# A change to a kernel

A Trainium2 kernel in raw Bass. Each change is traced through the code before it is run; then its result is given, and at the end why.

## The inputs

From the reference program:

~~~python
kernel_name = 'mk_conv_preact_d4_conv_nchw16_r4_758e38'
~~~

The reference program's inputs, by name, type and shape:

~~~text
x: float32 [8, 16, 128, 128]
L0_conv_weights: float32 [16, 16, 3, 3]
L0_conv_biases: float32 [16]
L2_conv_weight: float32 [16, 16, 3, 3]
L3_conv_K: float32 [3, 3, 16, 16]
~~~

## The kernel

This version passes the check below. Parts that the changes do not touch are left out, as marked.

~~~python
import concourse.bass as bass
import numpy as np
from concourse import mybir
from contextlib import ExitStack
B, C, H, W = 8, 16, 128, 128
G = 8
GC = C // G
EPS = 1e-5
TAPS = 3
WIN = 8
OUT_ROWS = WIN - TAPS + 1
NBLK = -(-H // OUT_ROWS)
LAST_ROW = H + 1 - WIN
OP = OUT_ROWS * C
FULL = (NBLK - 1) * OUT_ROWS
SPLIT_G = [(0, 4), (4, 4), (8, 4), (12, 4), (16, 4), (20, 2)]
NG = len(SPLIT_G)
WN = TAPS * OP
NMAT = 4
ROUNDS = C // (2 * NMAT)
NCHK = C // NMAT
STEPS = 5
K_IDENT = 0
K_SEL = K_IDENT + 128
K_RES = K_SEL + 128
K_TAP = K_RES + WN
K_HOT = K_TAP + TAPS * OUT_ROWS
K_EDGE = K_HOT + G
K_SHARE = K_EDGE + 4
K_ALL = K_SHARE + 4
def window_row(k):
    return OUT_ROWS * k - 1 if k < NBLK - 1 else LAST_ROW
# ... lines 33 to 35 left out
    row, ch = q // C, q % C
# ... lines 37 to 60 left out
    return c
def at(per, b, n=0):
    return b * per + n
def wait(eng, sem, value):
    if isinstance(value, int) and value <= 0:
        return
    eng.wait_ge(sem, value)
def build(nc, x, w0, b0, w2, w3, consts, y, rows_dram):
    f32, f32r = mybir.dt.float32, mybir.dt.float32r
    ALU, ACT, AX = mybir.AluOpType, mybir.ActivationFunctionType, mybir.AxisListType
    ctx = ExitStack()
    with ctx:
        def sb(name, shape, dt=f32):
            return ctx.enter_context(nc.sbuf_tensor(name, shape, dt))
        def pb(name, shape):
            return ctx.enter_context(nc.psum_tensor(name, shape, f32))
        def sem(name):
            return ctx.enter_context(nc.semaphore(name))
# ... lines 79 to 123 left out
            def __init__(self, name, own, host):
                self.name, self.base = name, own.base
                self.win, self.d, self.out, self.w, self.scaled = host.win, host.d, host.out, host.w, host.scaled
                self.col = sb(f"col_{name}", [128, 16])
                self.mv = sb(f"mv_{name}", [128, 2, 2])
                self.bn = sb(f"bn_{name}", [128, NBLK // 3 + 1, 6])
                self.s_stat, self.s_sum, self.s_ve, self.s_sd = own.s_stat, own.s_sum, own.s_ve, own.s_sd
                self.s_fix, self.s_w, self.s_dh, self.s_dl = own.s_fix, own.s_w, own.s_dh, own.s_dl
                self.s_acc, self.s_out, self.s_chain = own.s_acc, own.s_out, own.s_chain
        cA, cC = Conv("A", w0), Conv("C", w2)
        cD = Conv("D", w3, cA.d)
        cA1 = Lodger("A1", cA, cC)
        s_pad = sem("pad_C_ready")
# ... lines 137 to 139 left out
        DN = sb("DN", [H, C, W])
# ... lines 141 to 145 left out
        R = [[sb(f"R{s}{j}", [128, NMAT, 128]) for j in range(2)] for s in range(2)]
        V = [sb(f"V{ch}", [128, NMAT, 128]) for ch in range(NCHK)]
        U = [sb(f"U{ch}", [128, NMAT, 128]) for ch in range(NCHK)]
        sums = sb("sums", [128, 2, C])
        top = sb("top", [2 * C, 1])
        diag = sb("diag", [2 * C, 2 * C])
        norms = sb("norms", [128, C])
        scl = sb("scl", [128, 4, C])
        conv_ps = [pb(f"conv_ps{i}", [128, 4, W]) for i in range(2)]
        R_ps = [pb(f"R_ps{s}", [128, NMAT, 128]) for s in range(2)]
        V_ps = [pb(f"V_ps{s}", [128, NMAT, 128]) for s in range(2)]
        win_ps = pb("win_ps", [128, 512])
# ... lines 158 to 192 left out
        SP_X, POOL_X = (0, 1, 2, 5), (3, 4)
        SP_ROWS, POOL_ROWS = (0, 2, 3, 5), (1, 4)
        SP_Y, POOL_Y = (0, 2, 4, 5), (1, 3)
        def windows_of(groups):
            return sum(SPLIT_G[g][1] for g in groups)
# ... lines 198 to 203 left out
        def x1_moved(b):
            return at(16 * n_x1, b, -16 * n_x1_pool * (1 if isinstance(b, int) and b == 1 else 2))
        def load_x(eng, b, g):
# ... lines 207 to 209 left out
            if second:
                eng.wait_ge(s_zero, 2)
            else:
                wait(eng, cA.s_dl, at(NG, b - 1, g + 1))
            k0, kn = SPLIT_G[g]
            for k in range(k0, k0 + kn):
# ... lines 216 to 220 left out
        def rows_from_windows(eng, b, g, done=s_x1, first=0):
            if g == first:
                wait(eng, s_keep, at(1, b))
                wait(eng, s_U, at(NCHK, b - 1, 2))
            eng.wait_ge(cA.s_out, at(NG, b, g + 1))
            k0, kn = SPLIT_G[g]
            out = (cA1 if isinstance(b, int) and b == 1 else cA).out
            for k in range(k0, k0 + kn):
# ... lines 229 to 231 left out
                else:
                    first_row = FULL - (LAST_ROW + 1)
                    eng.dma_start(x1[FULL:H, :, :], out[first_row * C:OP, k, :]).then_inc(s_x1, 16)
        def store_x2(sp, b, ch):
            if ch == 0:
                wait(sp, cC.s_win, at(16 * n_x2, b))
            sp.wait_ge(s_x2, at(NCHK, b, ch + 1))
            cs = slice(NMAT * ch, NMAT * (ch + 1))
            sp.dma_start(rows_dram[1:H + 1, cs, :], x2[:, cs, :]).then_inc(s_xs, 16)
        def store_x2_edges(sp, b):
            sp.wait_ge(s_x2, at(NCHK, b, NCHK))
            sp.dma_start(rows_dram[0:1, :, :], x2[H - 1:H, :, :]).then_inc(s_xs, 16)
            sp.dma_start(rows_dram[H + 1:H + 2, :, :], x2[0:1, :, :]).then_inc(s_xs, 16)
        def load_x2(sp, b, g):
            if g == 0:
                wait(sp, cC.s_dl, at(NG, b))
                if isinstance(b, int) and b == 0:
                    sp.wait_ge(cA.s_dl, 2 * NG)
                sp.wait_ge(s_xs, at(16 * n_xs, b, 16 * n_xs))
            k0, kn = SPLIT_G[g]
            regular = min(kn, NBLK - 1 - k0)
            def windows(first_row, n):
                return bass.AP(tensor=rows_dram.tensor, offset=rows_dram.offset + first_row * C * W,
                               ap=[[W, WIN * C], [OUT_ROWS * C * W, n], [1, W]])
            sp.dma_start(cC.win[:, k0:k0 + regular, :], windows(OUT_ROWS * k0, regular)).then_inc(cC.s_win, 16)
            if regular < kn:
                sp.dma_start(cC.win[:, NBLK - 1:NBLK, :], windows(LAST_ROW + 1, 1)).then_inc(cC.s_win, 16)
        def windows_from_windows(sp, b):
            sp.wait_ge(cC.s_out, at(NG, b, NG))
            wait(sp, cD.s_dl, at(NG, b))
            o, w, last = cC.out, cD.win, NBLK - 1
            above = window_row(last) - OUT_ROWS * (last - 1)
            below = OUT_ROWS * last - (LAST_ROW + 1)
            sp.dma_start(w[C:C + OP, :, :], o[:, :, :]).then_inc(cD.s_win, 16)
            sp.dma_start(w[0:C, 1:last, :], o[OP - C:OP, 0:last - 1, :]).then_inc(cD.s_win, 16)
            sp.dma_start(w[0:C, last, :], o[above * C:(above + 1) * C, last - 1, :]).then_inc(cD.s_win, 16)
            sp.dma_start(w[(WIN - 1) * C:, 0:last - 1, :], o[0:C, 1:last, :]).then_inc(cD.s_win, 16)
            sp.dma_start(w[(WIN - 1) * C:, last - 1, :], o[below * C:(below + 1) * C, last, :])\
                .then_inc(cD.s_win, 16)
        TAIL = [(k0, k1, min(k1 // SPLIT_G[0][1] + 1, NG)) for k0, k1 in ((0, 9), (9, 18), (18, NBLK))]
        n_tail = [3, 3, 5]
        def windows_from_windows_last(sp):
            o, w, last = cC.out, cD.win, NBLK - 1
            wait(sp, cD.s_dl, at(NG, B - 1))
            for (k0, k1, groups), s in zip(TAIL, s_tail):
                sp.wait_ge(cC.s_out, at(NG, B - 1, groups))
                sp.dma_start(w[C:C + OP, k0:k1, :], o[:, k0:k1, :]).then_inc(s, 16)
                a0, a1 = max(k0, 1), min(k1, last)
                sp.dma_start(w[0:C, a0:a1, :], o[OP - C:OP, a0 - 1:a1 - 1, :]).then_inc(s, 16)
                b1 = min(k1, last - 1)
                sp.dma_start(w[(WIN - 1) * C:, k0:b1, :], o[0:C, k0 + 1:b1 + 1, :]).then_inc(s, 16)
            above = window_row(last) - OUT_ROWS * (last - 1)
            below = OUT_ROWS * last - (LAST_ROW + 1)
            sp.dma_start(w[0:C, last, :], o[above * C:(above + 1) * C, last - 1, :]).then_inc(s_tail[-1], 16)
            sp.dma_start(w[(WIN - 1) * C:, last - 1, :], o[below * C:(below + 1) * C, last, :])\
                .then_inc(s_tail[-1], 16)
        def store_y(sp, b, groups=range(NG), done=None):
            done = done or s_y
            def rows(lo, hi):
                return y[bass.ds(b, 1), :, lo:hi, :].rearrange("b c h w -> (b h) c w")
            wait(sp, s_ycol, at(1, b, 1))
            if 0 in groups:
                sp.dma_start(rows(H - 1, H), cC.out[OP - C:OP, NBLK - 1, :]).then_inc(s_yrow, 16)
            for g in groups:
                k0, kn = SPLIT_G[g]
                wait(sp, cD.s_out, at(NG, b, g + 1))
                for k in reversed(range(k0, k0 + kn)):
                    if k < NBLK - 1:
                        sp.dma_start(rows(OUT_ROWS * k, OUT_ROWS * (k + 1)), cD.out[:, k, :]).then_inc(done, 16)
                    else:
                        first = FULL - (LAST_ROW + 1)
                        sp.dma_start(rows(FULL, H - 1), cD.out[first * C:OP - C, k, :]).then_inc(done, 16)
        def newton(dve, link, inv, ve, sd, t1, t2):
            link(dve.reciprocal(t1, sd))
            link(dve.tensor_tensor(t2, t1, t1, ALU.mult))
            link(dve.tensor_tensor(t2, t2, ve, ALU.mult))
            link(dve.tensor_scalar(t2, t2, -0.5, 1.5, ALU.mult, ALU.add))
            link(dve.tensor_tensor(inv, t1, t2, ALU.mult))
        class Chain:
            def __init__(self, eng, s, per, b, done=0):
                self.eng, self.s, self.per, self.b, self.n = eng, s, per, b, done
            def __call__(self, ins):
                self.n += 1
                ins.then_inc(self.s, 1)
                self.eng.wait_ge(self.s, at(self.per, self.b, self.n))
        MEAN, NEG, VE, SD, T1, T2, INV, OUTB, DEV, ADD, SPARE, PART, SUM = 0, 1, 2, 3, 4, 5, 6, 7, 8, 10, 12, 13, 14
        def col(c, j, n=1, rows=128):
            return c.col[0:rows, j:j + n]
        NWIN_1, NWIN_2, NWIN_3 = 3, 8, 5
        NWIN = NWIN_1 + NWIN_2 + NWIN_3 + 2
        def is_tail(c, b):
            return c is cD and isinstance(b, int) and b == B - 1
        def shares(dve, link, c, b, main, last):
            rows, j = (OP, 2) if is_tail(c, b) else (128, 0)
            link(dve.tensor_tensor(col(c, PART, rows=rows), last, share[0:rows, j + 1:j + 2], ALU.mult))
            dve.scalar_tensor_tensor(col(c, SUM, rows=rows), main, share[0:rows, j:j + 1],
                                     col(c, PART, rows=rows), ALU.mult, ALU.add).then_inc(c.s_stat, 1)
        def win_stats_1(dve, c, b, *parts):
# ... lines 330 to 332 left out
            for part in parts:
# ... lines 334 to 339 left out
                    dve.wait_ge(c.s_win, at(16 * n, turn, 16 * n))
                for j in (range(3), range(3, 6), range(6, last))[part]:
                    if tail:
                        dve.wait_ge(cC.s_out, at(NG, b, (3 * j + 2) // SPLIT_G[0][1] + 1))
                    dve.bn_stats(c.bn[0:rows, j, :], src[:, 3 * j:3 * j + 3, :])
                if part == 2:
                    link = Chain(dve, c.s_chain, NWIN, b)
                    link(dve.bn_stats(c.bn[0:rows, last, :], src[:, NBLK - 1, :]))
                    dve.memset(col(c, SPARE), 0.0)
                    dve.bn_aggr(c.mv[0:rows, 0, :], c.bn[0:rows, 0:last, :])
# ... lines 350 to 380 left out
        def last_window(dve, c):
            return dve.tensor_scalar(c.win[:, NBLK - 1, :], c.win[:, NBLK - 1, :], edge_keep[:, 1:2],
                                     col(c, ADD + 1), ALU.mult, ALU.add)
        def win_stats_3(dve, c, b):
            link = Chain(dve, c.s_chain, NWIN, b, NWIN_1 + NWIN_2)
            dve.wait_ge(c.s_sum, at(2, b, 2))
            dve.tensor_scalar(col(c, VE), win_ps[:, 1:2], EPS, None, ALU.add).then_inc(c.s_ve, 1)
            dve.wait_ge(c.s_sd, at(1, b, 1))
            newton(dve, link, col(c, INV), col(c, VE), col(c, SD), col(c, T1), col(c, T2))
        def win_weights(dve, c, b):
            conv_weights(dve, Chain(dve, c.s_chain, NWIN, b, NWIN - 2), c, b, col(c, INV))
        def conv_weights(dve, link, c, b, inv):
            if c is not cA1:
                wait(dve, c.s_acc, at(NG, b))
            if c is cC and isinstance(b, int) and b == 0:
                dve.wait_ge(cA.s_acc, 2 * NG)
            link(dve.scalar_tensor_tensor(c.scaled[:, :], c.base[:, :], inv, residual, ALU.mult, ALU.add))
            link(dve.tensor_copy(c.w[:, 0, :], c.scaled[:, :]))
            dve.tensor_tensor(c.w[:, 1, :], c.scaled[:, :], c.w[:, 0, :].bitcast(f32), ALU.subtract)\
                .then_inc(c.s_w, 1)
        def low_parts(dve, c, b, g):
            k0, kn = SPLIT_G[g]
            dve.wait_ge(c.s_dh, at(NG, b, g + 1))
            dve.scalar_tensor_tensor(c.d[:, 1, k0:k0 + kn, 1:W + 1], c.win[:, k0:k0 + kn, :], col(c, MEAN),
                                     c.d[:, 0, k0:k0 + kn, 1:W + 1].bitcast(f32),
                                     ALU.subtract, ALU.subtract).then_inc(c.s_dl, 1)
        def high_parts(act, c, b, g):
            k0, kn = SPLIT_G[g]
            if c is cD:
                if isinstance(b, int) and b + 2 >= B:
                    act.wait_ge(cA.s_acc, at(NG, B))
                else:
                    act.wait_ge(cA.s_acc, at(NG, b + 2, g + 1))
            if is_tail(c, b) and g == 2:
                act.wait_ge(s_tail[1], 16 * n_tail[1])
            if is_tail(c, b) and g == 4:
                act.wait_ge(s_tail[2], 16 * n_tail[2])
            if is_tail(c, b) and g == 5:
                act.wait_ge(s_last, 1)
            if g == 0:
                act.wait_ge(c.s_fix, at(1, b, 1))
                if c is not cA1:
                    wait(act, c.s_acc, at(NG, b))
                if c is cC and isinstance(b, int) and b == 0:
                    act.wait_ge(cA.s_acc, 2 * NG)
                if c is cA:
                    wait(act, cD.s_acc, at(NG, b - 2))
                if c is cC:
                    act.wait_ge(c.s_win, at(16 * n_x2, b, 16 * n_x2))
            act.activation(c.d[:, 0, k0:k0 + kn, 1:W + 1], c.win[:, k0:k0 + kn, :], ACT.Identity,
                           bias=col(c, NEG)).then_inc(c.s_dh, 1)
        def win_mean(pe, c, b):
            rows = OP if is_tail(c, b) else 128
            pe.wait_ge(c.s_stat, at(2, b, 1))
            pe.matmul(win_ps[:, 0:1], same_group[0:rows, :], col(c, SUM, rows=rows), start=True, stop=True)\
                .then_inc(c.s_sum, 1)
        def win_var(pe, c, b):
            rows = OP if is_tail(c, b) else 128
            pe.wait_ge(c.s_stat, at(2, b, 2))
            pe.matmul(win_ps[:, 1:2], same_group[0:rows, :], col(c, SUM, rows=rows), start=True, stop=True)\
                .then_inc(c.s_sum, 1)
        NROW = 4 + 5
        def row_stats_1(dve, rows, s_bn, half):
            for g in range(half * G // 2, (half + 1) * G // 2):
                ins = dve.bn_stats(st[:, g, :], rows[:, GC * g:GC * (g + 1), :])
            if half == 1:
                ins.then_inc(s_bn, 1)
        def row_stats_2(dve, link, s_bn, s_sum, t, b):
            mean = t[:, 0, :]
            halves = st[:, :, :].rearrange("p g (a t) -> p (g a) t", t=3)
            dve.wait_ge(s_bn, at(2, b, 1))
            dve.wait_ge(s_sum, at(2, b, 1))
            link(dve.tensor_reduce(mean, row_ps[:, 0:2 * G].rearrange("p (g a) -> p g a", a=2), AX.X, ALU.add))
            d, sq = dev[:, 0, :], dev[:, 1, :]
            link(dve.tensor_tensor(d.rearrange("p (g a) -> p g a", a=2),
                                   halves[:, :, 1].rearrange("p (g a) -> p g a", a=2),
                                   mean.unsqueeze(2).broadcast_to([128, G, 2]), ALU.subtract))
            link(dve.scalar_tensor_tensor(sq, d, float(GC * W // 2), d, ALU.mult, ALU.mult))
            dve.tensor_tensor(sq, sq, halves[:, :, 2], ALU.add).then_inc(s_bn, 1)
        def row_stats_3(dve, link, s_sum, s_ve, t, b):
            dve.wait_ge(s_sum, at(2, b, 2))
            link(dve.tensor_reduce(t[:, 4, :], row_ps[:, 2 * G:4 * G].rearrange("p (g a) -> p g a", a=2),
                                   AX.X, ALU.add))
            dve.tensor_scalar(t[:, 2, :], t[:, 4, :], EPS, None, ALU.add).then_inc(s_ve, 1)
        def row_stats_4(dve, link, s_sd, t, b):
            dve.wait_ge(s_sd, at(1, b, 1))
            newton(dve, link, t[:, 1, :], t[:, 2, :], t[:, 3, :], t[:, 4, :], t[:, 5, :])
        def row_mean(pe, s_bn, s_sum, b):
            pe.wait_ge(s_bn, at(2, b, 1))
            pe.matmul(row_ps[:, 0:2 * G], ones_mean[:, :],
                      st[:, :, :].rearrange("p g (a t) -> p (g a) t", t=3)[:, :, 1],
                      start=True, stop=True).then_inc(s_sum, 1)
        def row_var(pe, s_bn, s_sum, b):
            pe.wait_ge(s_bn, at(2, b, 2))
            pe.matmul(row_ps[:, 2 * G:4 * G], ones_var[:, :], dev[:, 1, :], start=True, stop=True)\
                .then_inc(s_sum, 1)
        def conv_group(pe, c, b, g, prev, beside=False):
            k0, kn = SPLIT_G[g]
            if g == 0:
                pe.wait_ge(c.s_w, at(1, b, 1))
            pe.wait_ge(c.s_dl, at(NG, b, g + 1))
            if c is cC:
                pe.wait_ge(s_pad, at(NG, b, g + 1))
            if beside and g < 2:
                pe.wait_ge(s_V0, at(NCHK, b + 1, 2 + g + 1))
            elif g >= 2:
                pe.wait_ge(c.s_out, at(NG, b, g - 1))
            elif prev is not None:
                pe.wait_ge(prev[0].s_out, at(NG, prev[1], NG - 1 + g))
            n = 0
            for dx in range(TAPS):
                for wp, dp in ((0, 0), (0, 1), (1, 0)):
                    ins = pe.matmul(conv_ps[g % 2][0:OP, 0:kn, :], c.w[:, wp, dx * OP:(dx + 1) * OP],
                                    c.d[:, dp, k0:k0 + kn, dx:dx + W], start=n == 0, stop=n == 8)
                    n += 1
            ins.then_inc(c.s_acc, 1)
        def conv_out(act, c, b, g):
            k0, kn = SPLIT_G[g]
            act.wait_ge(c.s_acc, at(NG, b, g + 1))
            if g == 0:
                if c is cA and not (isinstance(b, int) and b == 0):
                    act.wait_ge(s_x1, x1_moved(b))
                if c is cC and isinstance(b, int) and b == 0:
                    act.wait_ge(s_x1, x1_moved(2))
                    act.wait_ge(s_x1_pool, 2 * 16 * n_x1_pool)
                if c is cC:
                    wait(act, cD.s_win, at(16 * n_x3, b))
                    wait(act, s_ycol, at(1, b))
                    wait(act, s_yrow, at(16, b))
                if c is cD:
                    wait(act, s_y, at(16 * n_y, b))
            wn = W - 1 if c is cD else W
            act.activation(c.out[:, k0:k0 + kn, 0:wn], conv_ps[g % 2][0:OP, 0:kn, 0:wn], ACT.Identity,
                           bias=col(c, OUTB, rows=OP)).then_inc(c.s_out, 1)
        def copy_column(pool, out, in_):
            p, *n = out.shape
            ones = ones_all[0:p, 0:int(np.prod(n))]
            if len(n) == 3:
                ones = ones.rearrange("p (a k o) -> p a k o", a=n[0], o=1)
            else:
                ones = ones.unsqueeze(2)
            return pool.tensor_tensor(out, in_, ones, ALU.mult)
        def y_column(pool, i):
            pool.wait_ge(cC.s_out, at(NG, i, NG))
            wait(pool, s_y, at(16 * n_y, i))
            copy_column(pool, cD.out[:, :, W - 1:W], cC.out[:, :, W - 1:W]).then_inc(s_ycol, 1)
        per_R = NCHK * (STEPS - 1)
        per_V = NCHK * (STEPS - 1)
        per_Vp = NCHK * STEPS
        T_ps = [V_ps[0], V_ps[1], conv_ps[0], conv_ps[1]]
        def n_R(r, k, s):
            return 2 * (STEPS - 1) * r + 2 * k + s + 1
        def n_Vp(r, k, s):
            return 2 * STEPS * r + 2 * k + s + 1
# ... lines 535 to 553 left out
        def pe_gram(pe, b, ch):
            s = ch % 2
            if ch >= 2:
                pe.wait_ge(s_R, at(per_R, b, n_R(0, STEPS - 2, s)))
            for m in range(NMAT):
                ins = pe.matmul(R_ps[s][:, m, :], DN[:, NMAT * ch + m, :], DN[:, NMAT * ch + m, :],
                                start=True, stop=True)
            ins.then_inc(s_Gr, 1)
        def pe_norms(pe, b, prev, nxt):
            wait(pe, s_x2, at(NCHK, b))
            for ch in range(NCHK):
                if ch == NCHK - 1:
                    pe_gram(pe, b, 0)
                pe.wait_ge(s_DN, at(NCHK, b, ch + 1))
                if ch >= 2:
                    if isinstance(b, int) and b < 2:
                        pe.wait_ge(cA.s_out, at(NG, 1, NG + ch - 3))
                    else:
                        pe.wait_ge(cD.s_out, at(NG, b - 2, NG + ch - 3))
                for m in range(NMAT):
                    ins = pe.transpose(T_ps[ch][:, m, :], DN[:, NMAT * ch + m, :], ident)
                ins.then_inc(s_T, 1)
            pe_gram(pe, b, 1)
            for g in range(NG):
                if nxt and prev and g == 1:
                    win_mean(pe, cA, b + 1)
                if prev:
                    conv_group(pe, cC, b - 1, g, None, True)
                if g == 2:
                    pe.wait_ge(s_abs, at(1, b, 1))
                    pe.transpose(row_ps[0:2 * C, 128:256], sums[:, :, :].rearrange("p a c -> p (a c)"), ident)\
                        .then_inc(s_nT, 1)
                if g == 3:
                    pe.wait_ge(s_dg, at(1, b, 1))
                    pe.matmul(row_ps[:, 256:256 + 2 * C], ones_all[0:2 * C, :], diag[:, :],
                              start=True, stop=True).then_inc(s_nB, 1)
        def pe_step(pe, b, r, k):
            for s in range(2):
                ch = 2 * r + s
                Rk = R[s][(k + r) % 2]
                if k == 0:
                    pe.wait_ge(s_R0, at(NCHK, b, ch + 1))
                    pe.wait_ge(s_V0, at(NCHK, b, ch + 1))
                    if r > 0:
                        pe.wait_ge(s_x2, at(NCHK, b, ch - 1))
                else:
                    pe.wait_ge(s_R, at(per_R, b, n_R(r, k - 1, s)))
                if k < STEPS - 1:
                    for m in range(NMAT):
                        ins = pe.matmul(R_ps[s][:, m, :], Rk[:, m, :], Rk[:, m, :], start=True, stop=True)
                    ins.then_inc(s_Rp, 1)
                elif r + 1 < ROUNDS:
                    pe_gram(pe, b, ch + 2)
                if k > 0:
                    pe.wait_ge(s_V, at(per_V, b, n_R(r, k - 1, s)))
                for m in range(NMAT):
                    ins = pe.matmul(V_ps[s][:, m, :], Rk[:, m, :], V[ch][:, m, :], start=True, stop=True)
                ins.then_inc(s_Vp, 1)
        def pe_cycle(pe, i, prev, nxt, nxt2):
            pe_norms(pe, i, prev, nxt)
            if nxt and prev:
                win_var(pe, cA, i + 1)
            for k in range(STEPS):
                pe_step(pe, i, 0, k)
            for g in range(NG):
                if prev and nxt:
                    conv_group(pe, cA, i + 1, g, (cC, i - 1))
                if prev and nxt and g == 2:
                    win_mean(pe, cD, i - 1)
                if prev and nxt and g == 4:
                    win_var(pe, cD, i - 1)
            for k in range(STEPS):
                pe_step(pe, i, 1, k)
# ... lines 627 to 631 left out
                    row_mean(pe, sB_bn, sB_sum, i + 1)
            if nxt:
                row_var(pe, sB_bn, sB_sum, i + 1)
            for g in range(NG):
                if prev:
                    conv_group(pe, cD, i - 1, g, (cA, i + 1) if nxt else (cC, i - 1))
                if g == 2:
                    row_mean(pe, sC_bn, sC_sum, i)
                if g == 3:
                    row_var(pe, sC_bn, sC_sum, i)
        def pe_end(pe):
            i = B - 1
            for g in range(NG):
                conv_group(pe, cC, i, g, (cD, i - 1))
            win_mean(pe, cD, i)
            win_var(pe, cD, i)
            for g in range(NG):
                conv_group(pe, cD, i, g, (cC, i))
        def act_sqrt(act, s_ve, s_sd, out, in_, b):
            act.wait_ge(s_ve, at(1, b, 1))
            act.activation(out, in_, ACT.Sqrt).then_inc(s_sd, 1)
        def act_norms(act, b, prev, nxt):
            for ch in range(NCHK):
                act.wait_ge(s_T, at(NCHK, b, ch + 1))
                act.activation(V[ch][:, :, :], T_ps[ch][:, :, :], ACT.Copy).then_inc(s_V0, 1)
            for g in range(NG):
                if prev and g < 2:
                    high_parts(act, cC, b - 1, 2 + 2 * g)
                    high_parts(act, cC, b - 1, 3 + 2 * g)
                if prev:
                    conv_out(act, cC, b - 1, g)
                if nxt and prev and g >= 3:
                    high_parts(act, cA, b + 1, g - 3)
        def act_step(act, b, r, k, s):
            act.wait_ge(s_Rp, at(per_R, b, n_R(r, k, s)))
            if k > 0:
                act.wait_ge(s_Vp, at(per_Vp, b, n_Vp(r, k - 1, s)))
            act.activation(R[s][(k + 1 + r) % 2][:, :, :], R_ps[s][:, :, :], ACT.Copy).then_inc(s_R, 1)
        def win_sqrt(act, c, b):
            act_sqrt(act, c.s_ve, c.s_sd, col(c, SD), col(c, VE), b)
        def keep_x1(act, b):
            wait(act, s_xs, at(16 * n_xs, b))
            c1 = NMAT * NCHK // 2
            act.activation(x2[:, c1:C, :], x1[:, c1:C, :], ACT.Copy).then_inc(s_keep, 1)
        def act_cycle(act, i, prev, nxt, nxt2):
# ... lines 677 to 685 left out
                    high_parts(act, cA, i + 1, 5)
                if k == 2:
                    keep_x1(act, i)
            for g in range(NG):
                if nxt and prev:
                    conv_out(act, cA, i + 1, g)
                if nxt and prev and g == 4:
                    win_sqrt(act, cD, i - 1)
            for k in range(STEPS - 1):
                act_step(act, i, 1, k, 0)
# ... lines 696 to 699 left out
                    if k >= 1:
                        high_parts(act, cD, i - 1, 2 * k - 2)
                        high_parts(act, cD, i - 1, 2 * k - 1)
            for g in range(NG):
                if prev:
                    conv_out(act, cD, i - 1, g)
                if nxt and g == 0:
                    act_sqrt(act, sB_ve, sB_sd, tB[:, 3, :], tB[:, 2, :], i + 1)
                if g == 3:
                    act_sqrt(act, sC_ve, sC_sd, tC[:, 3, :], tC[:, 2, :], i)
            high_parts(act, cC, i, 0)
            high_parts(act, cC, i, 1)
        def act_end(act):
            i = B - 1
            for g in range(2, NG):
                high_parts(act, cC, i, g)
            for g in range(NG):
                conv_out(act, cC, i, g)
            win_sqrt(act, cD, i)
            for g in range(NG):
                high_parts(act, cD, i, g)
            for g in range(NG):
                conv_out(act, cD, i, g)
        NROW_B = NROW + 1
        perB = NROW_B + 5
# ... lines 725 to 758 left out
        def dve_R0(dve, b, ch):
            s = ch % 2
            dve.wait_ge(s_Gr, at(NCHK, b, ch + 1))
            if ch >= 2:
                dve.wait_ge(s_Vp, at(per_Vp, b, n_Vp(0, STEPS - 2, s)))
            for m in range(NMAT):
                ins = dve.scalar_tensor_tensor(R[s][ch // 2][:, m, :], R_ps[s][:, m, :],
                                               scl[:, 1, NMAT * ch + m:NMAT * ch + m + 1], ident,
                                               ALU.mult, ALU.subtract)
            ins.then_inc(s_R0, 1)
# ... lines 769 to 789 left out
        def dve_rows_C_mean(dve, link, b):
            row_stats_2(dve, link, sC_bn, sC_sum, tC, b)
            link(dve.tensor_tensor(pick[:, 0, :], tC[:, 0, :], onehot, ALU.mult))
            link(dve.tensor_reduce(col(cC, MEAN), pick[:, 0, :], AX.X, ALU.add))
            dve.tensor_scalar(col(cC, NEG), col(cC, MEAN), -1.0, None, ALU.mult).then_inc(cC.s_fix, 1)
            link(dve.tensor_copy(col(cC, OUTB), col(cC, MEAN)))
        def dve_rows_C_weights(dve, link, b):
            row_stats_4(dve, link, sC_sd, tC, b)
            link(dve.tensor_tensor(pick[:, 1, :], tC[:, 1, :], onehot, ALU.mult))
            link(dve.tensor_reduce(col(cC, INV), pick[:, 1, :], AX.X, ALU.add))
            conv_weights(dve, link, cC, b, col(cC, INV))
            assert link.n == perRC, link.n
        def dve_rows_B_end(dve, link, b):
            row_stats_4(dve, link, sB_sd, tB, b)
            link(dve.tensor_tensor(tB[:, 4, :], tB[:, 2, :], tB[:, 1, :], ALU.mult))
            assert link.n == NROW_B, link.n
# ... lines 806 to 917 left out
        def pool_DN(pool, b):
            pool.wait_ge(sB_bn, at(2, b, 2))
            wait(pool, s_Gr, at(NCHK, b))
            for ch in range(NCHK):
                gs = slice(ch * NMAT // GC, (ch + 1) * NMAT // GC)
                pool.tensor_tensor(
                    DN[:, NMAT * ch:NMAT * (ch + 1), :].rearrange("p (g a) w -> p g (a w)", a=GC),
                    x1[:, NMAT * ch:NMAT * (ch + 1), :].rearrange("p (g a) w -> p g (a w)", a=GC),
                    tB[:, 0, gs].unsqueeze(2).broadcast_to([128, NMAT // GC, GC * W]),
                    ALU.subtract).then_inc(s_DN, 1)
        def pool_pads(pool, b, *groups):
            for g in groups:
                k0, kn = SPLIT_G[g]
                pool.wait_ge(cC.s_dl, at(NG, b, g + 1))
                d = cC.d[:, :, k0:k0 + kn, :]
                copy_column(pool, d[:, :, :, 0:1], d[:, :, :, W:W + 1].bitcast(f32))
                copy_column(pool, d[:, :, :, W + 1:W + 2], d[:, :, :, 1:2].bitcast(f32)).then_inc(s_pad, 1)
        def pool_add(pool, b, ch):
            pool.wait_ge(s_V, at(per_V, b, n_R(ch // 2, STEPS - 2, ch % 2)))
            if ch == 2:
                pool.wait_ge(s_keep, at(1, b, 1))
            kept = x1 if ch < 2 else x2
            pool.tensor_tensor(U[ch][:, :, :], V[ch][:, :, :], kept[:, NMAT * ch:NMAT * (ch + 1), :],
                               ALU.add).then_inc(s_U, 1)
# ... lines 942 to 964 left out
        def cycles(eng, cycle):
            cycle(eng, 0, False, True, True)
            cycle(eng, 1, True, True, True)
            with eng.Fori(2, B - 2) as i:
                cycle(eng, i, True, True, True)
            cycle(eng, B - 2, True, True, False)
            cycle(eng, B - 1, True, False, False)
        def load_taps(sp, c):
            sp.dma_start(c.compact[:, :, :, :].rearrange("p y x c -> p (y x c)"),
                         bass.AP(tensor=c.weights.tensor, offset=c.weights.offset,
                                 ap=[[0, WIN], [TAPS * TAPS * C, C], [1, TAPS * TAPS * C]]))\
                .then_inc(s_wld if c is cA else s_wrest, 16)
# ... lines 977 to 1022 left out
        def _(act):
            win_sqrt(act, cA, 0)
            for g in range(NG):
                high_parts(act, cA, 0, g)
            for g in range(NG):
                conv_out(act, cA, 0, g)
                if g == 3:
                    win_sqrt(act, cA1, 1)
                    high_parts(act, cA1, 1, 0)
                    high_parts(act, cA1, 1, 1)
                if g == 4:
                    high_parts(act, cA1, 1, 2)
            for g in range(3, NG):
                high_parts(act, cA1, 1, g)
            for g in range(NG):
                conv_out(act, cA1, 1, g)
                if g == 5:
                    act_sqrt(act, sB_ve, sB_sd, tB[:, 3, :], tB[:, 2, :], 0)
            cycles(act, act_cycle)
            act_end(act)
# ... lines 1043 to 1077 left out
        def _(pe):
            pe.wait_ge(s_cst, 16)
            pe.wait_ge(s_init, 3 + 2 * 2)
            win_mean(pe, cA, 0)
            win_var(pe, cA, 0)
            for g in range(NG):
                conv_group(pe, cA, 0, g, None)
                if g == 2:
                    win_mean(pe, cA1, 1)
                if g == 3:
                    win_var(pe, cA1, 1)
            for g in range(NG):
                conv_group(pe, cA1, 1, g, (cA, 0))
                if g == 3:
                    row_mean(pe, sB_bn, sB_sum, 0)
            row_var(pe, sB_bn, sB_sum, 0)
            cycles(pe, pe_cycle)
            pe_end(pe)
def kernel(x, L0_conv_weights, L0_conv_biases, L2_conv_weight, L3_conv_K):
    import concourse.bacc as bacc
    from concourse.bass_utils import run_bass_kernel_spmd
    def taps(w):
        return np.ascontiguousarray(w)
# ... lines 1101 to 1109 left out
    args = [nc.dram_tensor(n, a.shape, mybir.dt.from_np(a.dtype), kind="ExternalInput").ap()
            for n, a in arrays.items()]
    y = nc.dram_tensor("y", (B, C, H, W), mybir.dt.float32, kind="ExternalOutput").ap()
    rows_dram = nc.dram_tensor("rows_dram", (H + 2, C, W), mybir.dt.float32, kind="Internal").ap()
# ... lines 1114 to 1117 left out
~~~

## The check

Each version is built for the chip and then run in the instruction-level simulator with its race detector on. The run must end, and the outputs must be finite and agree with the reference within bounds. A version can fail by a data race, a semaphore race, a deadlock, NaN or inf, wrong values, a read of memory that it has not written, or a refusal by the build. The simulator fills memory that was never written with NaN and refuses most reads of bytes that still belong to an earlier tile. The race detector takes semaphore waits and drains, with what follows from them, as order. Queue order serves between TensorE's matmuls and transposes, except in the row-tile case below; on another engine it does not order a compute instruction's write after an earlier compute instruction's read, whatever the distance. It also counts as data races, when nothing orders them, two engines on one PSUM bank and 32-partition quadrant, reads included; two matmuls from different row tiles of one tiling mode into one bank and quadrant; and two Pool instructions in which different Q7 cores both read or both write the same 16 partitions, the cores being counted from each operand's start partition. A wait on an engine's compute instruction covers its earlier compute instructions. Most reads of SBUF or PSUM bytes last written under another tensor's name are refused, padding included.

## Change 1, to the kernel above

~~~diff
--- before.py
+++ after.py
@@ -15,6 +15,10 @@
 FULL = (NBLK - 1) * OUT_ROWS
 SPLIT_G = [(0, 4), (4, 4), (8, 4), (12, 4), (16, 4), (20, 2)]
 NG = len(SPLIT_G)
+CONV_ROWS = 3
+CONV_G = [(k, min(CONV_ROWS, NBLK - k)) for k in range(0, NBLK, CONV_ROWS)]
+CG = len(CONV_G)
+PITCH = W + 2
 WN = TAPS * OP
 NMAT = 4
 ROUNDS = C // (2 * NMAT)
@@ -61,6 +65,11 @@
     return c
 def at(per, b, n=0):
     return b * per + n
+def convs_of(g):
+    return -(-(SPLIT_G[g][0] + SPLIT_G[g][1]) // CONV_ROWS)
+def split_of(j):
+    last_row = CONV_G[j][0] + CONV_G[j][1] - 1
+    return last_row // SPLIT_G[0][1]
 def wait(eng, sem, value):
     if isinstance(value, int) and value <= 0:
         return
@@ -151,7 +160,7 @@
         diag = sb("diag", [2 * C, 2 * C])
         norms = sb("norms", [128, C])
         scl = sb("scl", [128, 4, C])
-        conv_ps = [pb(f"conv_ps{i}", [128, 4, W]) for i in range(2)]
+        conv_ps = [pb(f"conv_ps{i}", [128, 512]) for i in range(2)]
         R_ps = [pb(f"R_ps{s}", [128, NMAT, 128]) for s in range(2)]
         V_ps = [pb(f"V_ps{s}", [128, NMAT, 128]) for s in range(2)]
         win_ps = pb("win_ps", [128, 512])
@@ -222,7 +231,7 @@
             if g == first:
                 wait(eng, s_keep, at(1, b))
                 wait(eng, s_U, at(NCHK, b - 1, 2))
-            eng.wait_ge(cA.s_out, at(NG, b, g + 1))
+            eng.wait_ge(cA.s_out, at(CG, b, convs_of(g)))
             k0, kn = SPLIT_G[g]
             out = (cA1 if isinstance(b, int) and b == 1 else cA).out
             for k in range(k0, k0 + kn):
@@ -257,8 +266,8 @@
             if regular < kn:
                 sp.dma_start(cC.win[:, NBLK - 1:NBLK, :], windows(LAST_ROW + 1, 1)).then_inc(cC.s_win, 16)
         def windows_from_windows(sp, b):
-            sp.wait_ge(cC.s_out, at(NG, b, NG))
-            wait(sp, cD.s_dl, at(NG, b))
+            sp.wait_ge(cC.s_out, at(CG, b, CG))
+            wait(sp, cD.s_acc, at(CG, b))
             o, w, last = cC.out, cD.win, NBLK - 1
             above = window_row(last) - OUT_ROWS * (last - 1)
             below = OUT_ROWS * last - (LAST_ROW + 1)
@@ -268,13 +277,13 @@
             sp.dma_start(w[(WIN - 1) * C:, 0:last - 1, :], o[0:C, 1:last, :]).then_inc(cD.s_win, 16)
             sp.dma_start(w[(WIN - 1) * C:, last - 1, :], o[below * C:(below + 1) * C, last, :])\
                 .then_inc(cD.s_win, 16)
-        TAIL = [(k0, k1, min(k1 // SPLIT_G[0][1] + 1, NG)) for k0, k1 in ((0, 9), (9, 18), (18, NBLK))]
+        TAIL = [(k0, k1, min(k1 // CONV_ROWS + 1, CG)) for k0, k1 in ((0, 9), (9, 18), (18, NBLK))]
         n_tail = [3, 3, 5]
         def windows_from_windows_last(sp):
             o, w, last = cC.out, cD.win, NBLK - 1
             wait(sp, cD.s_dl, at(NG, B - 1))
             for (k0, k1, groups), s in zip(TAIL, s_tail):
-                sp.wait_ge(cC.s_out, at(NG, B - 1, groups))
+                sp.wait_ge(cC.s_out, at(CG, B - 1, groups))
                 sp.dma_start(w[C:C + OP, k0:k1, :], o[:, k0:k1, :]).then_inc(s, 16)
                 a0, a1 = max(k0, 1), min(k1, last)
                 sp.dma_start(w[0:C, a0:a1, :], o[OP - C:OP, a0 - 1:a1 - 1, :]).then_inc(s, 16)
@@ -294,7 +303,7 @@
                 sp.dma_start(rows(H - 1, H), cC.out[OP - C:OP, NBLK - 1, :]).then_inc(s_yrow, 16)
             for g in groups:
                 k0, kn = SPLIT_G[g]
-                wait(sp, cD.s_out, at(NG, b, g + 1))
+                wait(sp, cD.s_out, at(CG, b, convs_of(g)))
                 for k in reversed(range(k0, k0 + kn)):
                     if k < NBLK - 1:
                         sp.dma_start(rows(OUT_ROWS * k, OUT_ROWS * (k + 1)), cD.out[:, k, :]).then_inc(done, 16)
@@ -340,9 +349,11 @@
                     dve.wait_ge(c.s_win, at(16 * n, turn, 16 * n))
                 for j in (range(3), range(3, 6), range(6, last))[part]:
                     if tail:
-                        dve.wait_ge(cC.s_out, at(NG, b, (3 * j + 2) // SPLIT_G[0][1] + 1))
+                        dve.wait_ge(cC.s_out, at(CG, b, j + 1))
                     dve.bn_stats(c.bn[0:rows, j, :], src[:, 3 * j:3 * j + 3, :])
                 if part == 2:
+                    if tail:
+                        dve.wait_ge(cC.s_out, at(CG, b, CG))
                     link = Chain(dve, c.s_chain, NWIN, b)
                     link(dve.bn_stats(c.bn[0:rows, last, :], src[:, NBLK - 1, :]))
                     dve.memset(col(c, SPARE), 0.0)
@@ -391,9 +402,9 @@
             conv_weights(dve, Chain(dve, c.s_chain, NWIN, b, NWIN - 2), c, b, col(c, INV))
         def conv_weights(dve, link, c, b, inv):
             if c is not cA1:
-                wait(dve, c.s_acc, at(NG, b))
+                wait(dve, c.s_acc, at(CG, b))
             if c is cC and isinstance(b, int) and b == 0:
-                dve.wait_ge(cA.s_acc, 2 * NG)
+                dve.wait_ge(cA.s_acc, 2 * CG)
             link(dve.scalar_tensor_tensor(c.scaled[:, :], c.base[:, :], inv, residual, ALU.mult, ALU.add))
             link(dve.tensor_copy(c.w[:, 0, :], c.scaled[:, :]))
             dve.tensor_tensor(c.w[:, 1, :], c.scaled[:, :], c.w[:, 0, :].bitcast(f32), ALU.subtract)\
@@ -408,9 +419,9 @@
             k0, kn = SPLIT_G[g]
             if c is cD:
                 if isinstance(b, int) and b + 2 >= B:
-                    act.wait_ge(cA.s_acc, at(NG, B))
+                    act.wait_ge(cA.s_acc, at(CG, B))
                 else:
-                    act.wait_ge(cA.s_acc, at(NG, b + 2, g + 1))
+                    act.wait_ge(cA.s_acc, at(CG, b + 2, convs_of(g)))
             if is_tail(c, b) and g == 2:
                 act.wait_ge(s_tail[1], 16 * n_tail[1])
             if is_tail(c, b) and g == 4:
@@ -420,11 +431,11 @@
             if g == 0:
                 act.wait_ge(c.s_fix, at(1, b, 1))
                 if c is not cA1:
-                    wait(act, c.s_acc, at(NG, b))
+                    wait(act, c.s_acc, at(CG, b))
                 if c is cC and isinstance(b, int) and b == 0:
-                    act.wait_ge(cA.s_acc, 2 * NG)
+                    act.wait_ge(cA.s_acc, 2 * CG)
                 if c is cA:
-                    wait(act, cD.s_acc, at(NG, b - 2))
+                    wait(act, cD.s_acc, at(CG, b - 2))
                 if c is cC:
                     act.wait_ge(c.s_win, at(16 * n_x2, b, 16 * n_x2))
             act.activation(c.d[:, 0, k0:k0 + kn, 1:W + 1], c.win[:, k0:k0 + kn, :], ACT.Identity,
@@ -475,28 +486,29 @@
             pe.matmul(row_ps[:, 2 * G:4 * G], ones_var[:, :], dev[:, 1, :], start=True, stop=True)\
                 .then_inc(s_sum, 1)
         def conv_group(pe, c, b, g, prev, beside=False):
-            k0, kn = SPLIT_G[g]
+            k0, kn = CONV_G[g]
             if g == 0:
                 pe.wait_ge(c.s_w, at(1, b, 1))
-            pe.wait_ge(c.s_dl, at(NG, b, g + 1))
+            pe.wait_ge(c.s_dl, at(NG, b, split_of(g) + 1))
             if c is cC:
-                pe.wait_ge(s_pad, at(NG, b, g + 1))
+                pe.wait_ge(s_pad, at(NG, b, split_of(g) + 1))
             if beside and g < 2:
                 pe.wait_ge(s_V0, at(NCHK, b + 1, 2 + g + 1))
             elif g >= 2:
-                pe.wait_ge(c.s_out, at(NG, b, g - 1))
+                pe.wait_ge(c.s_out, at(CG, b, g - 1))
             elif prev is not None:
-                pe.wait_ge(prev[0].s_out, at(NG, prev[1], NG - 1 + g))
-            n = 0
+                pe.wait_ge(prev[0].s_out, at(CG, prev[1], CG - 1 + g))
+            n, cols = 0, (kn - 1) * PITCH + W
             for dx in range(TAPS):
                 for wp, dp in ((0, 0), (0, 1), (1, 0)):
-                    ins = pe.matmul(conv_ps[g % 2][0:OP, 0:kn, :], c.w[:, wp, dx * OP:(dx + 1) * OP],
-                                    c.d[:, dp, k0:k0 + kn, dx:dx + W], start=n == 0, stop=n == 8)
+                    run = c.d[:, dp, :, :].rearrange("p k w -> p (k w)")
+                    ins = pe.matmul(conv_ps[g % 2][0:OP, 0:cols], c.w[:, wp, dx * OP:(dx + 1) * OP],
+                                    run[:, k0 * PITCH + dx:k0 * PITCH + dx + cols], start=n == 0, stop=n == 8)
                     n += 1
             ins.then_inc(c.s_acc, 1)
         def conv_out(act, c, b, g):
-            k0, kn = SPLIT_G[g]
-            act.wait_ge(c.s_acc, at(NG, b, g + 1))
+            k0, kn = CONV_G[g]
+            act.wait_ge(c.s_acc, at(CG, b, g + 1))
             if g == 0:
                 if c is cA and not (isinstance(b, int) and b == 0):
                     act.wait_ge(s_x1, x1_moved(b))
@@ -510,7 +522,8 @@
                 if c is cD:
                     wait(act, s_y, at(16 * n_y, b))
             wn = W - 1 if c is cD else W
-            act.activation(c.out[:, k0:k0 + kn, 0:wn], conv_ps[g % 2][0:OP, 0:kn, 0:wn], ACT.Identity,
+            got = conv_ps[g % 2][0:OP, 0:kn * PITCH].rearrange("p (k w) -> p k w", w=PITCH)
+            act.activation(c.out[:, k0:k0 + kn, 0:wn], got[:, :, 0:wn], ACT.Identity,
                            bias=col(c, OUTB, rows=OP)).then_inc(c.s_out, 1)
         def copy_column(pool, out, in_):
             p, *n = out.shape
@@ -521,13 +534,13 @@
                 ones = ones.unsqueeze(2)
             return pool.tensor_tensor(out, in_, ones, ALU.mult)
         def y_column(pool, i):
-            pool.wait_ge(cC.s_out, at(NG, i, NG))
+            pool.wait_ge(cC.s_out, at(CG, i, CG))
             wait(pool, s_y, at(16 * n_y, i))
             copy_column(pool, cD.out[:, :, W - 1:W], cC.out[:, :, W - 1:W]).then_inc(s_ycol, 1)
         per_R = NCHK * (STEPS - 1)
         per_V = NCHK * (STEPS - 1)
         per_Vp = NCHK * STEPS
-        T_ps = [V_ps[0], V_ps[1], conv_ps[0], conv_ps[1]]
+        T_ps = [V_ps[0], V_ps[1]] + [conv_ps[j][:, :].rearrange("p (m w) -> p m w", m=NMAT) for j in range(2)]
         def n_R(r, k, s):
             return 2 * (STEPS - 1) * r + 2 * k + s + 1
         def n_Vp(r, k, s):
@@ -567,23 +580,23 @@
                 pe.wait_ge(s_DN, at(NCHK, b, ch + 1))
                 if ch >= 2:
                     if isinstance(b, int) and b < 2:
-                        pe.wait_ge(cA.s_out, at(NG, 1, NG + ch - 3))
+                        pe.wait_ge(cA.s_out, at(CG, 1, CG + ch - 3))
                     else:
-                        pe.wait_ge(cD.s_out, at(NG, b - 2, NG + ch - 3))
+                        pe.wait_ge(cD.s_out, at(CG, b - 2, CG + ch - 3))
                 for m in range(NMAT):
                     ins = pe.transpose(T_ps[ch][:, m, :], DN[:, NMAT * ch + m, :], ident)
                 ins.then_inc(s_T, 1)
             pe_gram(pe, b, 1)
-            for g in range(NG):
+            for g in range(CG):
                 if nxt and prev and g == 1:
                     win_mean(pe, cA, b + 1)
                 if prev:
                     conv_group(pe, cC, b - 1, g, None, True)
-                if g == 2:
+                if g == 3:
                     pe.wait_ge(s_abs, at(1, b, 1))
                     pe.transpose(row_ps[0:2 * C, 128:256], sums[:, :, :].rearrange("p a c -> p (a c)"), ident)\
                         .then_inc(s_nT, 1)
-                if g == 3:
+                if g == 5:
                     pe.wait_ge(s_dg, at(1, b, 1))
                     pe.matmul(row_ps[:, 256:256 + 2 * C], ones_all[0:2 * C, :], diag[:, :],
                               start=True, stop=True).then_inc(s_nB, 1)
@@ -615,12 +628,12 @@
                 win_var(pe, cA, i + 1)
             for k in range(STEPS):
                 pe_step(pe, i, 0, k)
-            for g in range(NG):
+            for g in range(CG):
                 if prev and nxt:
                     conv_group(pe, cA, i + 1, g, (cC, i - 1))
-                if prev and nxt and g == 2:
+                if prev and nxt and g == 3:
                     win_mean(pe, cD, i - 1)
-                if prev and nxt and g == 4:
+                if prev and nxt and g == 6:
                     win_var(pe, cD, i - 1)
             for k in range(STEPS):
                 pe_step(pe, i, 1, k)
@@ -632,20 +645,20 @@
                     row_mean(pe, sB_bn, sB_sum, i + 1)
             if nxt:
                 row_var(pe, sB_bn, sB_sum, i + 1)
-            for g in range(NG):
+            for g in range(CG):
                 if prev:
                     conv_group(pe, cD, i - 1, g, (cA, i + 1) if nxt else (cC, i - 1))
-                if g == 2:
+                if g == 3:
                     row_mean(pe, sC_bn, sC_sum, i)
-                if g == 3:
+                if g == 5:
                     row_var(pe, sC_bn, sC_sum, i)
         def pe_end(pe):
             i = B - 1
-            for g in range(NG):
+            for g in range(CG):
                 conv_group(pe, cC, i, g, (cD, i - 1))
             win_mean(pe, cD, i)
             win_var(pe, cD, i)
-            for g in range(NG):
+            for g in range(CG):
                 conv_group(pe, cD, i, g, (cC, i))
         def act_sqrt(act, s_ve, s_sd, out, in_, b):
             act.wait_ge(s_ve, at(1, b, 1))
@@ -654,14 +667,14 @@
             for ch in range(NCHK):
                 act.wait_ge(s_T, at(NCHK, b, ch + 1))
                 act.activation(V[ch][:, :, :], T_ps[ch][:, :, :], ACT.Copy).then_inc(s_V0, 1)
-            for g in range(NG):
+            for g in range(CG):
                 if prev and g < 2:
                     high_parts(act, cC, b - 1, 2 + 2 * g)
                     high_parts(act, cC, b - 1, 3 + 2 * g)
                 if prev:
                     conv_out(act, cC, b - 1, g)
-                if nxt and prev and g >= 3:
-                    high_parts(act, cA, b + 1, g - 3)
+                if nxt and prev and g in (4, 5, 7):
+                    high_parts(act, cA, b + 1, (4, 5, 7).index(g))
         def act_step(act, b, r, k, s):
             act.wait_ge(s_Rp, at(per_R, b, n_R(r, k, s)))
             if k > 0:
@@ -686,10 +699,10 @@
                     high_parts(act, cA, i + 1, 5)
                 if k == 2:
                     keep_x1(act, i)
-            for g in range(NG):
+            for g in range(CG):
                 if nxt and prev:
                     conv_out(act, cA, i + 1, g)
-                if nxt and prev and g == 4:
+                if nxt and prev and g == 6:
                     win_sqrt(act, cD, i - 1)
             for k in range(STEPS - 1):
                 act_step(act, i, 1, k, 0)
@@ -700,12 +713,12 @@
                     if k >= 1:
                         high_parts(act, cD, i - 1, 2 * k - 2)
                         high_parts(act, cD, i - 1, 2 * k - 1)
-            for g in range(NG):
+            for g in range(CG):
                 if prev:
                     conv_out(act, cD, i - 1, g)
                 if nxt and g == 0:
                     act_sqrt(act, sB_ve, sB_sd, tB[:, 3, :], tB[:, 2, :], i + 1)
-                if g == 3:
+                if g == 5:
                     act_sqrt(act, sC_ve, sC_sd, tC[:, 3, :], tC[:, 2, :], i)
             high_parts(act, cC, i, 0)
             high_parts(act, cC, i, 1)
@@ -713,12 +726,12 @@
             i = B - 1
             for g in range(2, NG):
                 high_parts(act, cC, i, g)
-            for g in range(NG):
+            for g in range(CG):
                 conv_out(act, cC, i, g)
             win_sqrt(act, cD, i)
             for g in range(NG):
                 high_parts(act, cD, i, g)
-            for g in range(NG):
+            for g in range(CG):
                 conv_out(act, cD, i, g)
         NROW_B = NROW + 1
         perB = NROW_B + 5
@@ -1024,19 +1037,19 @@
             win_sqrt(act, cA, 0)
             for g in range(NG):
                 high_parts(act, cA, 0, g)
-            for g in range(NG):
+            for g in range(CG):
                 conv_out(act, cA, 0, g)
-                if g == 3:
+                if g == 5:
                     win_sqrt(act, cA1, 1)
                     high_parts(act, cA1, 1, 0)
                     high_parts(act, cA1, 1, 1)
-                if g == 4:
+                if g == 6:
                     high_parts(act, cA1, 1, 2)
             for g in range(3, NG):
                 high_parts(act, cA1, 1, g)
-            for g in range(NG):
+            for g in range(CG):
                 conv_out(act, cA1, 1, g)
-                if g == 5:
+                if g == 7:
                     act_sqrt(act, sB_ve, sB_sd, tB[:, 3, :], tB[:, 2, :], 0)
             cycles(act, act_cycle)
             act_end(act)
@@ -1080,15 +1093,15 @@
             pe.wait_ge(s_init, 3 + 2 * 2)
             win_mean(pe, cA, 0)
             win_var(pe, cA, 0)
-            for g in range(NG):
+            for g in range(CG):
                 conv_group(pe, cA, 0, g, None)
-                if g == 2:
+                if g == 3:
                     win_mean(pe, cA1, 1)
-                if g == 3:
+                if g == 5:
                     win_var(pe, cA1, 1)
-            for g in range(NG):
+            for g in range(CG):
                 conv_group(pe, cA1, 1, g, (cA, 0))
-                if g == 3:
+                if g == 5:
                     row_mean(pe, sB_bn, sB_sum, 0)
             row_var(pe, sB_bn, sB_sum, 0)
             cycles(pe, pe_cycle)
~~~

### Trace

1. Hunks in order.
   - Constants: `CONV_G`, `CG`, `PITCH`, `convs_of`, `split_of`.
   - `conv_ps` becomes [128, 512].
   - `rows_from_windows`, `windows_from_windows`, `TAIL`, `windows_from_windows_last` and `store_y` wait on `s_out` in units of `CG`. One wait moves from `cD.s_dl` to `cD.s_acc`.
   - Tail statistics, `conv_weights` and `high_parts` get new `s_out` and `s_acc` counts.
   - `conv_group` and `conv_out` use flat runs of pitch 130.
   - `y_column` and `T_ps` change.
   - PE, ACT and start-up loops run over `CG`, with their side work placed at new indices.

2. Constants. NBLK = ceil(128/6) = 22. `CONV_G` is (0,3), (3,3), ..., (18,3), (21,1), so CG = 8. `split_of` for j = 0..7 has last rows 2, 5, 8, 11, 14, 17, 20, 21 and gives 0, 1, 2, 2, 3, 4, 5, 5. `convs_of` for g = 0..5 has row ends 4, 8, 12, 16, 20, 22 and gives 2, 3, 4, 6, 7, 8. Each covers the rows it must.

3. Does the flat run leave its tensor or its group? For kn = 3, `cols` = 2·130 + 128 = 388. At k0 = 18, dx = 2 the run ends at 2340 + 2 + 388 = 2730 = 21·130, the end of row 20. At k0 = 21 it ends at 2730 + 2 + 128 = 2860 = 22·130. The printed uses of columns 0 and `W + 1` fit a row of 130, although the allocation in `Conv.__init__` is left out. Every run stays inside its group's rows, so the waits at `split_of(g) + 1` cover it.

4. Who wrote the pad columns that the run crosses? Between two rows it takes columns 128 and 129 and the next row's 0 and 1. The old taps read columns 0 through 129 of every row, so no new byte is read. For C, `pe.wait_ge(s_pad, at(NG, b, split_of(g) + 1))` covers both rows. The products of these columns land at PSUM positions 128 and 129 of each pitch, and `got[:, :, 0:wn]` skips them.

5. PSUM. `got` spans 390 columns while the matmul writes 388. The last row's slice ends at 260 + 128 = 388, so no unwritten element is read; with kn = 1 both are 128. The output is 388 fp32 inside one bank of 512, within the Trainium skill's PSUM rule on one matmul output, and the moving operand of 388 is under 512. All nine matmuls of a group name the same columns, with `start=n == 0` first, so accumulation is uniform. `T_ps` on the flat tensor gives 4×128, and the transposes write all 512 columns before ACT reads them.

6. Does the two-bank rotation hold? Group g ≥ 2 waits for `s_out` g − 1, which is the output of group g − 2 in the same bank. CG = 8 is even, so the last users of banks 0 and 1 are groups 6 and 7. `CG + ch - 3` gives 7 for ch = 2 and 8 for ch = 3. The cross-image wait `CG - 1 + g` gives 7 and 8 as well. With `beside`, the `s_V0` waits of 3 and 4 chunks cover ACT's reads of the transposes.

7. The shared buffer `cD.d = cA.d`. `high_parts` for D, group 0, writes rows 0..3, which conv groups 0 and 1 of A read; `convs_of(0)` = 2 waits for both. Group 3 writes rows 12..15, last read by conv group 5, and `convs_of(3)` = 6. Group 5 asks for 8. In the other direction A's group 0 waits for `cD.s_acc` at `CG·(b-2)`, all of D's earlier convolutions. The lodger's use of C's `d` closes with `cA.s_acc, 2 * CG` = 16.

8. `windows_from_windows` now waits for `cD.s_acc` at CG·b. Does that still protect `cD.win` against `low_parts`? The eighth convolution of D waits for all six `s_dl`, so the old order follows from it. Can it hang? It sits beside `cC.s_out` for the same b, and PE issues D's convolution of b − 1 before C's of b, so nothing circular is added.

9. Consumers of outputs. `rows_from_windows` and `store_y` take `convs_of(g)`, which covers their rows. `TAIL` gives min(9//3+1, 8) = 4, min(18//3+1, 8) = 7 and 8. The first part reads through row 9, in conv group 3, the fourth. The second reads through row 18, in group 6, the seventh. `bn_stats` at j reads rows 3j..3j+2, exactly group j, with a wait for j + 1. Row 21 gets the added wait for CG before `src[:, NBLK - 1, :]`. These waits need the same split groups as before: 3, 5, 6.

10. Can ACT and PE block each other? In `act_norms` the high parts 2..5 of C are issued by g = 1, and parts 0 and 1 at the preceding cycle's end. The A parts follow `conv_out` 4, 5 and 7. PE group 7 needs six outputs, the sixth after A's `s_fix`; that statistic's `win_mean` was issued at g = 1. At start-up `win_sqrt(cA1)` follows output 5; PE group 7 needs only six outputs, and `win_var` stands after group 5. In the cycle `win_sqrt(cD)` follows output 6 while group 7 needs six. The row C square root follows output 5, again enough for group 7.

11. Does side work moved later on PE hang DVE? The transposes after group 3 need split 2, as before. The norm broadcast after group 5 now needs split 4 instead of 3. The `win_var` of D after group 6 of A needs split 5 instead of 4. `row_var` of C and the start-up `win_var` need split 4 instead of 3. If DVE waited for such a result before issuing that low part, a cycle would form. The DVE order in `dve_norms`, `dve_cycle` and `first_convs` is left out, so no cycle is shown; the risk stays open.

12. Remaining counts. `y_column` waits for CG·i + CG, all of C's outputs. `conv_weights` waits for CG·b before rewriting `c.w`. `load_x` and `load_x2` use `s_dl`, still in units of NG and still incremented per split group by `low_parts`. `s_pad` likewise remains per split group. No printed `s_out` or `s_acc` wait keeps NG.

13. Weighing. No printed line yields a race, stale read or wrong value. The riskiest new access is the run across row pads, closed by the `split_of` waits on `s_dl` and `s_pad` together with the slice `0:wn`. The residual danger is a deadlock from the later PE placements against unseen DVE order. The forecast is a pass.

Verdict before the run: it passes the check (chance of passing: 70 in 100).

### Result

The version passed the check. It also gave the right result on a Trainium2 chip.

## Why change 1 passed

A near version failed with a data race:

~~~text
RaceCondition: Single-core race (core 0)
WRITE(out_C) without proper synchronization with prior op READ(out_C) which is DVE instruction #1550, but this WRITE is only synchronized with DVE instructions through #1542.
Prior Instruction I-4119 : DVE BNStats out=[dt.float32@bn_D_set+42:[[48, 96], [1, 6]]] in=[dt.float32@out_C_set+2688:[[2816, 96], [1, 128]]]  update:S[chain_D]++1
Current Instruction I-2009 : ACT Activation wait:S[acc_C_ready]>=64 out=[dt.float32@out_C_set+2688:[[2816, 96], [1, 128]]] in=[dt.float32@conv_ps1_set:[[512, 96], [1, 128]], dt.float32@col_C_set+7:[[16, 96], [1, 1]], 1, 0] func=ActivationFunctionType.Identity  update:S[out_C_ready]++1
~~~

From that version to this one:

~~~diff
--- before.py
+++ after.py
@@ -268,5 +268,5 @@
         def windows_from_windows(sp, b):
             sp.wait_ge(cC.s_out, at(CG, b, CG))
-            wait(sp, cD.s_dl, at(NG, b))
+            wait(sp, cD.s_acc, at(CG, b))
             o, w, last = cC.out, cD.win, NBLK - 1
             above = window_row(last) - OUT_ROWS * (last - 1)
@@ -353,4 +353,6 @@
                     dve.bn_stats(c.bn[0:rows, j, :], src[:, 3 * j:3 * j + 3, :])
                 if part == 2:
+                    if tail:
+                        dve.wait_ge(cC.s_out, at(CG, b, CG))
                     link = Chain(dve, c.s_chain, NWIN, b)
                     link(dve.bn_stats(c.bn[0:rows, last, :], src[:, NBLK - 1, :]))
~~~

The easiest place to break was the D statistics of the last image, where DVE reads `cC.out` directly. Before the change, `j = 6` waited for (3·6+2)//4 + 1 = 6 = `NG` outputs, so row 21 was covered by the same wait. With `CONV_G` the loop's last wait is `j + 1` = 7 of 8, which covers rows 18 to 20. Row 21 is group 7, alone, and nothing in the loop waits for it.

The added `dve.wait_ge(cC.s_out, at(CG, b, CG))`, 64 at b = 7, stands before `dve.bn_stats(c.bn[0:rows, last, :], src[:, NBLK - 1, :])` and closes this.

The near version lacks it. Its message names that pair: a DVE BNStats reading `out_C_set+2688` = 21·128 on 96 partitions, and the ACT write of the same bytes after `acc_C_ready>=64` from `conv_ps1`, the bank of group 7. The read came first, so it took old bytes.

The deciding rule, from the message and the check, is that a read must be ordered after its producer by semaphore waits or drains, with what follows from them; the count comes from the code.

The other differing line, `cD.s_dl` to `cD.s_acc`, is not in the message. That line alone was not run; by the code the eighth D convolution already waits for all six `s_dl`.

The trace in hindsight. Step 9 decided it: it matched the wait for `j + 1` to group j alone and found "Row 21 gets the added wait for CG", the very line the near version lacks. Its `TAIL` counts 4, 7 and 8 recount correctly, as do 2730 and 2860 in step 3 and the bank counts 7 and 8 in step 6. One sentence of step 9 is too wide: "the same split groups as before: 3, 5, 6" holds for the last statistics wait of each part, but not for `TAIL`, whose second count, 7, needs conv group 6 and so all six split groups where the old count needed five; the pass shows that this did no harm. Step 11 left a deadlock open because the DVE order in `dve_norms`, `dve_cycle` and `first_convs` is left out; the pass settles that doubt. Step 3 rested the row of 130 on uses of `d`, its allocation being left out; the pass agrees. Step 13 called the run across row pads the riskiest access; the near run shows the row 21 read as one that did break.

To carry over. When work is regrouped and semaphore counts change unit, recount for each reader the last, short group: a wait that used to cover a leftover row by rounding may now stop one group before it.
